# A change to a kernel

A Trainium2 kernel in raw Bass. Each change is traced through the code before it is run; then its result is given, and at the end why.

## The inputs

From the reference program:

~~~python
kernel_name = 'mk_flamingo_gated_d2_seqx_r8_7bd7d8'
~~~

The reference program's inputs, by name, type and shape:

~~~text
x: float32 [4, 256, 256]
ctx_2048: float32 [4, 256, 256]
g_xattn: float32 [2]
g_ffn: float32 [2]
L0_ffn_gate_w: float32 [256, 8]
L0_ffn_w1: float32 [8, 256, 128]
L0_ffn_b1: float32 [8, 128]
L0_ffn_w2: float32 [8, 128, 256]
L0_ffn_b2: float32 [8, 256]
L0_ffn_shared_w1: float32 [256, 256]
L0_ffn_shared_b1: float32 [256]
L0_ffn_shared_w2: float32 [256, 256]
L0_ffn_shared_b2: float32 [256]
L1_ffn_rw1: float32 [256, 128]
L1_ffn_rw2: float32 [128, 8]
L1_ffn_w1: float32 [8, 256, 1024]
L1_ffn_b1: float32 [8, 1024]
L1_ffn_w2: float32 [8, 1024, 256]
L1_ffn_b2: float32 [8, 256]
~~~

## The kernel

This version passes the check below. Parts that the changes do not touch are left out, as marked.

~~~python
from contextlib import ExitStack
import numpy as np
import concourse.bass as bass
from concourse import mybir
F32 = mybir.dt.float32
BF16 = mybir.dt.bfloat16
F16 = mybir.dt.float16
I32 = mybir.dt.int32
U32 = mybir.dt.uint32
ALU = mybir.AluOpType
ACT = mybir.ActivationFunctionType
AX = mybir.AxisListType
P = 128
# ... lines 14 to 17 left out
X_SCALE = 256.0
W_SCALE = 64.0
G_SCALE = 16.0
# ... lines 21 to 25 left out
    def __init__(self, sem, step=1):
        self.sem, self.step, self.n = sem, step, 0
# ... lines 28 to 31 left out
def flamingo(nc, x, ctx, ctx_t, gates2, gate_w, w1a, b1a, w2a, b2a, rw1, rw2, w1d, b1d, w2d, b2d, out):
    N, D = x.shape
    T = N // P
    KC = D // P
    E = gate_w.shape[2]
    B = 4
    S = N // B
    HT = T // 2
    CA = w1a.shape[1]
    with ExitStack() as stack:
        def sb(name, shape, dt):
            return stack.enter_context(nc.sbuf_tensor(name, shape, dt))
        def sem(name):
            return stack.enter_context(nc.semaphore(name))
# ... lines 46 to 48 left out
        HID = w1d.shape[3]
        HC8 = HID // P
        PAIRS = 2 * N
        TILES = PAIRS // P + E - 1
# ... lines 53 to 60 stand in the diff
        def at(kb, shape, dt):
            size = 1
            for n in shape:
                size *= n
            words = size * mybir.dt.size(dt) // 4
            o = int(kb * 256)
            v = arena[:, o:o + words].bitcast(dt) if dt != F32 else arena[:, o:o + words]
            if len(shape) == 1:
                return v
            names = "abcd"[:len(shape)]
            return v.rearrange(f"p ({' '.join(names)}) -> p {' '.join(names)}",
                               **{c: n for c, n in zip(names, shape)})
        X = sb("X", [P, T, D], F32)
        ident = sb("ident", [P, P], F32)
        ident_h = sb("ident_h", [P, P], F16)
# ... lines 76 to 78 left out
        tg = sb("tg", [P, 4], F32)
# ... lines 80 to 100 left out
        after = sb("after", [P, P], F32)
# ... lines 102 to 114 left out
        HV = sb("HV", [P, 2, D], F32)
        NUM = at(88, [D], F32)
        W1 = W1_[:, :].bitcast(F16).rearrange("p (e s k n) -> p e s k n", e=E, s=2, k=KC)
        W2 = at(0, [E, HC8, 2, D], F16)
        STG = sb("STG", [P, 2, HID], F32)
        DHS = at(24, [T, D], F32)
        DHL = at(64, [T, 2, D], F16)
# ... lines 122 to 136 stand in the diff
        RW2 = sb("RW2", [P, 2, E], F16)
        B1D = sb("B1D", [P, E, HC8], F32)
        GB = sb("GB", [P, E, HC8], F32)
# ... lines 140 to 143 left out
        iota_tile = sb("iota_tile", [P, TILES], F32)
# ... lines 145 to 148 left out
        DTOP = sb("DTOP", [P, T, 8], F32)
        DTOPI = sb("DTOPI", [P, T, 8], U32)
        DTOPF = sb("DTOPF", [P, T, 2], F32)
        M01 = at(112.5, [T, 2, E], F32)
# ... lines 153 to 159 left out
        BASE = sb("BASE", [P, E], F32)
        SLOTQ = sb("SLOTQ", [P, T, E], F32)
# ... lines 162 to 168 stand in the diff
        COEF = sb("COEF", [P, T, 3 * E], F32)
        CF = sb("CF", [P, 2, T, E], F32)
        WKD = sb("WKD", [P, 2, T], F32)
# ... lines 172 to 217 left out
        bank = [stack.enter_context(nc.psum_tensor(f"bank{i}", [P, 512], F32)) for i in range(8)]
# ... lines 219 to 295 left out
        s_o_used = sem("attention_used")
# ... lines 297 to 303 stand in the diff
        s_whi = sem("weights_high")
        s_wlo = sem("weights_low")
        s_wlate = sem("late_weights_low")
        s_dconst = sem("d_constants_made")
# ... lines 308 to 310 left out
        s_dhhi = sem("d_ln_high")
        s_dhl = sem("d_ln_split")
# ... lines 313 to 320 left out
        s_m = sem("choice_masks")
# ... lines 322 to 328 stand in the diff
        s_ce_sb = sem("idle_outputs_in_sbuf")
        s_coef = sem("coefficients_ready")
        s_cf_ps = sem("coefficients_transposed")
        s_cf = sem("coefficients_t_in_sbuf")
        s_base = sem("idle_share_product")
        s_base_used = sem("idle_share_added")
        s_xr = [sem(f"tile_rows_landed{i}") for i in range(2)]
        s_xt_ps = sem("tile_rows_transposed")
        s_xt = sem("tile_rows_t_in_sbuf")
        s_dup = sem("tile_up_product")
        s_dadd = sem("tile_up_in_sbuf")
        s_dg = sem("tile_gelu")
        s_dgh = sem("tile_hidden_high")
# ... lines 342 to 351 stand in the diff
        ROUTED = [sum(c < E for _, c in UNITS[:n + 1]) for n in range(2 * CA)]
# ... lines 353 to 355 left out
        BLOCKS = 4 * E
# ... lines 357 to 371 left out
        def _(sp):
            def load_weights(i):
                if i >= 2:
                    sp.wait_ge(s_wlo, i - 1)
                sp.dma_start(STG[:, i % 2], weight_block(i)[0]).then_inc(s_stg[i % 2], 16)
# ... lines 377 to 380 left out
            sp.dma_start(WRAW, w1a.rearrange("p c k h -> p (c k h)")).then_inc(s_wl0, 16)
            sp.dma_start(WRAW2, w2a.rearrange("p c d -> p (c d)")).then_inc(s_wl0, 16)
            sp.dma_start(B9[:, :], b2a).then_inc(s_wl0, 16)
            sp.dma_start(CN, ctx.rearrange("(t p) d -> p t d", p=P)).then_inc(s_ctx, 16)
# ... lines 385 to 392 stand in the diff
                             KS[:, :, k]).then_inc(s_kparts_out, 16)
            sp.wait_ge(s_kparts_out, 16 * KC)
# ... lines 395 to 402 left out
            sp.wait_ge(s_up, 2 * CA)
# ... lines 404 to 406 left out
            def load_minus_max(b):
                sp.wait_ge(s_nms, b + 1)
# ... lines 409 to 417 left out
            for b in range(2, B):
                sp.wait_ge(s_p2, 12 * (b - 1))
# ... lines 420 to 423 left out
            for i in range(MIDDLE, D_BLOCKS[0]):
# ... lines 425 to 454 stand in the diff
        def _(pool):
            nc.gpsimd.memset(ident[:, :], 0.0).then_inc(s_pool, 1)
            nc.gpsimd.memset(neg_half[:, :], -0.5).then_inc(s_const, 1)
            nc.gpsimd.iota(iota_e[:, :], [[1, E]], base=0, channel_multiplier=0,
                           allow_small_or_imprecise_dtypes=True).then_inc(s_const, 1)
            pool.wait_ge(s_pool, 1)
            nc.gpsimd.affine_select(out=ident[:, :], in_=ident[:, :], compare_op=ALU.not_equal,
                                    fill=1.0, base=0, pattern=[[-1, P]],
                                    channel_multiplier=1).then_inc(s_const, 1)
            pool.wait_ge(s_const, 3)
            nc.gpsimd.tensor_copy(ident_h[:, :], ident[:, :]).then_inc(s_const, 1)
            nc.gpsimd.tensor_copy(ident_b[:, :], ident[:, :]).then_inc(s_const, 1)
            nc.gpsimd.memset(HV[:, 0], 0.0).then_inc(s_zero, 1)
            nc.gpsimd.memset(neg_mask[:, :], 0.0).then_inc(s_pool, 1)
            nc.gpsimd.memset(ones[:, :], 1.0).then_inc(s_pool, 1)
            nc.gpsimd.iota(hidden_n[:, :], [[-P, 2]], base=S - 1, channel_multiplier=-1,
                           allow_small_or_imprecise_dtypes=True).then_inc(s_masks, 1)
            nc.gpsimd.memset(floor[:, :], CAUSAL_FILL).then_inc(s_pool, 1)
            pool.wait_ge(s_pool, 4)
            nc.gpsimd.affine_select(out=neg_mask[:, :], in_=neg_mask[:, :], compare_op=ALU.is_ge, fill=NEVER,
                                    base=0, pattern=[[-1, P]], channel_multiplier=1).then_inc(s_masks, 1)
            nc.gpsimd.affine_select(out=after[:, :], in_=ones[:, :], compare_op=ALU.is_gt, fill=0.0,
                                    base=0, pattern=[[-1, P]], channel_multiplier=1).then_inc(s_masks, 1)
            nc.gpsimd.affine_select(out=floor[:, 1:2], in_=floor[:, 1:2], compare_op=ALU.not_equal, fill=-3e38,
                                    base=1 - P, pattern=[[0, 1]], channel_multiplier=1).then_inc(s_masks, 1)
            pool.wait_ge(s_camax, 1)
            nc.gpsimd.partition_all_reduce(camax_all[:, :, :].rearrange("p a b -> p (a b)"),
                                           camax[:, :, :].rearrange("p a b -> p (a b)"), P,
                                           bass.bass_isa.ReduceOp.max).then_inc(s_camax_all, 1)
# ... lines 484 to 489 stand in the diff
                    nc.gpsimd.tensor_tensor(
                        HV[:, i].rearrange("p (h d) -> p h d", h=HEADS),
                        SUFV[:, 2 * b + i].rearrange("p (h d) -> p h d", h=HEADS),
                        WM[:, b % 2, i].unsqueeze(2).broadcast_to([P, HEADS, DH]), ALU.mult).then_inc(s_hv, 1)
# ... lines 494 to 507 left out
            nc.gpsimd.tensor_tensor(KR, CT, KS[:, 0], ALU.subtract).then_inc(s_kr, 1)
# ... lines 509 to 560 left out
            nc.gpsimd.iota(iota_tile[:, :], [[1, TILES]], base=0, channel_multiplier=0,
                           allow_small_or_imprecise_dtypes=True).then_inc(s_dconst, 1)
            nc.gpsimd.iota(iota_full[:, :], [[P, T]], base=0, channel_multiplier=0,
                           allow_small_or_imprecise_dtypes=True).then_inc(s_dconst, 1)
# ... lines 565 to 590 stand in the diff
            act.dma_start(g_raw[:, :], gates2.partition_broadcast(P)).then_inc(s_g, 16)
# ... lines 592 to 594 left out
            nc.scalar.activation(KS[:, 0], CT, ACT.Copy).then_inc(s_khi, 1)
            act.wait_ge(s_g, 16)
            nc.scalar.activation(tg[:, :], g_raw[:, :], ACT.Tanh).then_inc(s_tg, 1)
            act.wait_ge(s_wl0, 80)
            for raw, dst in ((WRAW, W1A[:, 0].rearrange("p c k h -> p (c k h)")),
                             (GWR.rearrange("p k e -> p (k e)"), GWA[:, 0].rearrange("p k e -> p (k e)")),
                             (WRAW2, WRAW2)):
                nc.scalar.activation(dst, raw, ACT.Copy, scale=W_SCALE).then_inc(s_act, 1)
            act.wait_ge(s_act, 3)
            nc.scalar.activation(W2A[:, 0].rearrange("p c d -> p (c d)"), WRAW2, ACT.Copy).then_inc(s_act, 1)
# ... lines 605 to 771 left out
            for t in range(HT, T):
# ... lines 773 to 776 left out
                if t == HT:
                    for src, dst in ((RW1R.rearrange("p k h -> p (k h)"), RW1[:, 0].rearrange("p k h -> p (k h)")),
                                     (RW2R[:, :], RW2[:, 0])):
                        act.wait_ge(s_dw_small, 64)
                        nc.scalar.activation(dst, src, ACT.Copy, scale=W_SCALE).then_inc(s_rwh, 1)
            for j in range(2, 4):
                rows_t_out(j)
            for h in range(2):
                act.wait_ge(s_r, h + 1)
                nc.scalar.activation(R32[:, h * 512:(h + 1) * 512], bank[4 + h][:, :], ACT.Gelu,
                                     scale=1.0 / (X_SCALE * W_SCALE)).then_inc(s_rg, 1)
# ... lines 788 to 790 left out
            nc.scalar.activation(PR[:, :, :], LG[:, :, :], ACT.Exp,
# ... lines 792 to 799 stand in the diff
                            act.wait_ge(s_dadd, UP_BANKS * j + c // 2 + 1)
                        x = GD[:, q, c * P:(c + 1) * P]
                        ins = nc.scalar.activation(x, x, ACT.Gelu, bias=B1D[:, e, c:c + 1],
                                                   scale=1.0 / (X_SCALE * W_SCALE))
                    ins.then_inc(s_dg, 1)
                for hb in range(2):
                    act.wait_ge(s_dg, 2 * j + hb + 1)
                    if not first:
# ... lines 808 to 821 stand in the diff
            for h in range(2):
                pe.wait_ge(s_xq, h + 1)
                v = bank[h][:, :].bitcast(BF16).rearrange("p (k t n) -> p k t n", k=KC, t=HT)
# ... lines 825 to 828 left out
            for t in range(T):
                if t % HT == 0:
                    pe.wait_ge(s_xqt, t // HT + 1)
# ... lines 832 to 1072 left out
            for t in range(T):
                pe.wait_ge(s_rhl, t // HT + 1)
                for n, (a, b) in enumerate(passes):
                    mm = nc.tensor.matmul(bank[6][:, t * E:(t + 1) * E], RHL[:, a, t * P:(t + 1) * P], RW2[:, b],
# ... lines 1077 to 1083 stand in the diff
            for t in range(T - 1):
                nc.tensor.matmul(rank[:, (t + 1) * E:].rearrange("p (t e) -> p t e", e=E), ones_b[:, :],
                                 MSB[:, t:t + 1].broadcast_to([P, T - 1 - t, E]), start=False,
                                 stop=t == T - 2, skip_group_check=True)
            for t in range(T):
# ... lines 1089 to 1114 stand in the diff
            def tile_up(j, q, e, first=False):
                pe.wait_ge(s_xt, j + 1)
                for hb in range(UP_BANKS):
                    if not first:
                        pe.wait_ge(s_dadd, UP_BANKS * j + hb - UP_BANKS + 1)
                    for c in (2 * hb, 2 * hb + 1):
                        o = up_bank[hb][:, (c % 2) * 2 * P:(c % 2 + 1) * 2 * P]
                        for k in range(KC):
                            nc.tensor.matmul(o, W1[:, e, 0, k, c * P:(c + 1) * P],
                                             XT[:, q, k].rearrange("p s n -> p (s n)"),
                                             start=(k == 0), stop=False, skip_group_check=True)
                            mm = nc.tensor.matmul(o[:, 0:P], W1[:, e, 1, k, c * P:(c + 1) * P], XT[:, q, k, 0],
# ... lines 1127 to 1134 stand in the diff
                    pe.wait_ge(s_dgl, 2 * j + hb + 1)
                    for c in range(4 * hb, 4 * hb + 4):
                        nc.tensor.matmul(bank[6 + q][:, :], GDL[:, q, 0, c * P:(c + 1) * P],
                                         W2[:, e, c].rearrange("p s d -> p (s d)"), start=(c == 0), stop=False,
                                         skip_group_check=True)
                        mm = nc.tensor.matmul(bank[6 + q][:, 0:D], GDL[:, q, 1, c * P:(c + 1) * P],
                                              W2[:, e, c, 0], start=False, stop=(c == HC8 - 1),
                                              skip_group_check=True)
                mm.then_inc(s_dd, 1)
            pe.wait_ge(s_eid, 1)
            transpose_tile(0, 0, 0, first=True)
            for j in range(HEAD):
# ... lines 1147 to 1152 stand in the diff
            with pe.Fori(0, LOOPS) as i:
                e_before = expert_of(UNROLL * i + HEAD - 1)
                for r in range(UNROLL):
# ... lines 1156 to 1162 left out
            for j in range(TAIL, TILES):
                e = expert_of(j)
                tile_up(j, j % 2, e)
                if j + 1 < TILES:
                    transpose_tile(j + 1, (j + 1) % 2, (j + 1) // 2)
# ... lines 1168 to 1184 stand in the diff
            def step(instruction):
                dve.wait_ge(s_dve, done.on(instruction))
            def mark(instruction):
                return done.on(instruction)
            def here():
                dve.wait_ge(s_dve, done.n)
            v = nc.vector
            def ln_variance(h, n, size=HT):
# ... lines 1193 to 1199 left out
                v.tensor_scalar(ve[:, ts], mv[:, ts, 1], EPS, None, ALU.add).then_inc(s_ve, 1)
# ... lines 1201 to 1211 left out
            def round_fp8(dst, val, tmp):
                step(round_step(val, tmp))
                step(v.tensor_tensor(val, val, tmp, ALU.add))
                return v.tensor_tensor(dst, val, tmp, ALU.subtract)
            dve.wait_ge(s_const, 3)
# ... lines 1217 to 1222 stand in the diff
            for h in range(2):
# ... lines 1224 to 1483 left out
            v.tensor_tensor(LG[:, :, :], LG[:, :, :], LM[:, :].unsqueeze(2).broadcast_to([P, T, E]),
                            ALU.subtract).then_inc(s_dl, 1)
# ... lines 1486 to 1496 left out
            for k in range(2):
                mark(v.tensor_tensor(M01[:, :, k], iota_e[:, :].unsqueeze(1).broadcast_to([P, T, E]),
                                     DTOPF[:, :, k:k + 1].broadcast_to([P, T, E]), ALU.is_equal))
            here()
            mark(v.tensor_copy(M01B[:, :, :, :].rearrange("p t k e -> p (t k e)"),
# ... lines 1502 to 1511 stand in the diff
            step(v.tensor_tensor_scan(ENDT[:, :], ones[:, 0:E], NT[:, :], 0.0, ALU.mult, ALU.add))
            step(v.tensor_tensor(BASE[:, :], ENDT[:, :], NT[:, :], ALU.subtract))
            step(v.tensor_scalar(BASE[:, :], BASE[:, :], float(P), None, ALU.mult))
            step(v.tensor_tensor(SLOTQ[:, :, :], bank[4][:, 0:T * E].rearrange("p (t e) -> p t e", e=E),
                                 BASE[:, :].unsqueeze(1).broadcast_to([P, T, E]), ALU.add))
            for k in range(2):
# ... lines 1518 to 1540 stand in the diff
                step(v.tensor_tensor(CF[:, k], CF[:, k], ACTV[:, k].unsqueeze(1).broadcast_to([P, T, E]), ALU.mult))
                step(v.tensor_tensor(CF[:, k], CF[:, k], DTOP[:, :, k:k + 1].broadcast_to([P, T, E]), ALU.mult))
# ... lines 1543 to 1546 left out
            v.tensor_tensor(COEF[:, :, 2 * E:3 * E], COEF[:, :, 0:E], SLOTQ[:, :, :], ALU.add).then_inc(s_coef, 1)
            for i in D_BLOCKS[-2:]:
                _, hi, lo = weight_block(i)
# ... lines 1550 to 1564 stand in the diff
                    dve.wait_ge(s_dgl, 2 * j - 2)
                for hb in range(UP_BANKS):
# ... lines 1567 to 1569 left out
                    v.tensor_reduce(half, o, AX.X, ALU.add).then_inc(s_dadd, 1)
            def split_hidden(j, q, hb):
                dve.wait_ge(s_dgh, 2 * j + hb + 1)
# ... lines 1573 to 1592 stand in the diff
                    add_halves(j, q)
# ... lines 1594 to 1621 stand in the diff
    tokens, d = x.shape[0] * x.shape[1], x.shape[2]
    k = d // P
    experts = L0_ffn_gate_w.shape[1]
# ... lines 1625 to 1646 left out
def kernel(**inputs):
    import concourse.bacc as bacc
    from concourse.bass_utils import run_bass_kernel_spmd
    shape = inputs["x"].shape
    nc = bacc.Bacc("TRN2", target_bir_lowering=False, num_devices=1)
    arrays, args = {}, []
    for name, a in lay_out(**{n: np.asarray(a) for n, a in inputs.items()}).items():
        a = np.ascontiguousarray(a)
# ... lines 1655 to 1661 stand in the diff
~~~

## The check

Each version is built for the chip and then run in the instruction-level simulator with its race detector on. The run must end, and the outputs must be finite and agree with the reference within bounds. A version can fail by a data race, a semaphore race, a deadlock, NaN or inf, wrong values, a read of memory that it has not written, or a refusal by the build. The simulator fills memory that was never written with NaN and refuses most reads of bytes that still belong to an earlier tile.

## Change 1, to the kernel above

~~~diff
--- before.py
+++ after.py
@@ -53,8 +53,8 @@
         HEAD, UNROLL = 3, 4
         LOOPS = (TILES - HEAD - 1) // UNROLL
         TAIL = HEAD + UNROLL * LOOPS
-        sorted_rows = nc.dram_tensor("sorted_rows", [TILES * P, D], U32).ap()
-        routed_rows = nc.dram_tensor("routed_rows", [TILES * P, D], F32).ap()
+        ROW = D + E
+        token_rows = nc.dram_tensor("token_rows", [N, ROW], U32).ap()
         k_parts = nc.dram_tensor("k_parts", [3, D, N], BF16).ap()
         W1_ = sb("W1", [P, 64 * 256], F32)
         arena = sb("arena", [P, 113 * 256], F32)
@@ -122,15 +122,37 @@
         DHT = at(16, [KC, 2, N], F16)
         R32 = at(88, [N], F32)
         RHL = at(92, [2, N], F16)
-        GB16 = at(96, [HC8, E, 2 * E], F16)
-        COEF_T = at(98, [N], F32)
-        B24 = at(102, [D], F32)
-        XR = at(104, [2, 2, D], F16)
-        XT = at(106, [2, KC, 2, P], F16)
-        YS = at(108, [2, D], F32)
+        GROUPS, LANE = 4, 32
+        GB16 = at(96, [HC8, E, LANE], F16)
+        COEF_T = at(100, [N], F32)
+        B24 = at(104, [D], F32)
+        BX = at(105, [D], F32)
+        XR = at(106, [2, ROW], U32)
+        XRH = XR.rearrange("p q w -> p (q w)").bitcast(F16).rearrange("p (q w) -> p q w", q=2)[:, :, 0:2 * D]
+        XRG = XR.rearrange("p q w -> p (q w)").bitcast(F32).rearrange("p (q w) -> p q w", q=2)[:, :, D:ROW]
+        XT = at(108.25, [2, KC, 2, P], F16)
+        YS = at(110.25, [2, D], F32)
+        AOH = at(88, [2 * T, P], F16)
+        BOH = at(92, [2 * T, TILES], F16)
+        E01 = at(93, [2 * T, TILES], F32)
+        EOF_ = at(94.5, [TILES, E], F32)
+        GIF = at(95.25, [TILES], F32)
+        SIZ = at(95.375, [TILES], F32)
+        SIF = at(95.5, [TILES], F32)
+        iota_p = sb("iota_p", [P, P], F16)
+        iota_slot = sb("iota_slot", [P, TILES], F32)
+        token1 = sb("token1", [P, T], F32)
+        spare1 = sb("spare1", [P, 1], F32)
+        fold = sb("fold", [P, 2 * E], F32)
+        SMOD = sb("SMOD", [P, 2, T], U32)
+        SMODF = sb("SMODF", [P, 2, T], F32)
+        SDIVF = sb("SDIVF", [P, 2, T], F32)
+        DWE = at(95.75, [T, E], F32)
+        GI = sb("GI", [P, TILES], U32)
+        SI = sb("SI", [P, TILES], U32)
+        WS = sb("WS", [P, 2], F32)
         GD = at(64, [2, HID], F32)
         GDL = at(88, [2, 2, HID], F16)
-        YG = at(72, [T, 2, D], F32)
         RW1R = at(97.5, [KC, P], F32)
         RW1 = at(111, [2, KC, P], F16)
         RW2R = sb("RW2R", [P, E], F32)
@@ -162,7 +184,6 @@
         SLOTM = sb("SLOTM", [P, 2, T, E], F32)
         SLOTF = sb("SLOTF", [P, 2, T], F32)
         SLOT = sb("SLOT", [P, 2, T], U32)
-        EOF_ = sb("EOF", [P, TILES, E], F32)
         EIDF = sb("EIDF", [P, TILES], F32)
         EID = sb("EID", [P, TILES], I32)
         ACTV = sb("ACTV", [P, 2, E], F32)
@@ -297,7 +318,7 @@
         s_hv = sem("hidden_share_ready")
         s_obank = sem("o_banks_cleared")
         s_zero = sem("zeros_made")
-        s_fill = sem("sorted_rows_cleared")
+        s_fill = sem("spare_rows_cleared")
         s_dw_small = sem("d_small_weights_landed")
         s_stg = [sem(f"weights_landed{i}") for i in range(2)]
         s_wscaled = sem("weights_scaled")
@@ -322,7 +343,17 @@
         s_rank = sem("ranks_counted")
         s_slot = sem("slots_ready")
         s_eid = sem("tile_experts_ready")
-        s_scat = sem("rows_scattered")
+        s_onehot = sem("slot_one_hots_ready")
+        s_inv = sem("slot_tokens_product")
+        s_gi = sem("slot_rows_ready")
+        s_dwe = sem("expert_weights_of_tokens")
+        s_rows = sem("token_rows_stored")
+        s_fold = sem("group_fold_made")
+        s_cg = sem("idle_outputs_by_group")
+        s_cg_sb = sem("idle_outputs_by_group_in_sbuf")
+        s_ws = sem("tile_row_weights")
+        s_ysa = sem("tile_output_low_weighted")
+        s_sc = sem("tile_output_added")
         s_gb = sem("gelu_of_b1")
         s_gb16 = sem("gelu_of_b1_spread")
         s_ce = sem("idle_outputs_product")
@@ -342,10 +373,6 @@
         s_dgl = sem("tile_hidden_split")
         s_dd = sem("tile_down_product")
         s_ys = sem("tile_output_in_sbuf")
-        s_yst = [sem(f"tile_output_stored{i}") for i in range(2)]
-        s_yg = [sem(f"routed_rows_gathered{t}") for t in range(T)]
-        s_xout = sem("out_tile_ready")
-        s_out_ready = sem("out_ready")
         s_out = sem("out_stored")
         block = stack.enter_context(nc.Block())
         UNITS = [(h, c) for h in range(2) for c in [*range(E, CA), *range(E)]]
@@ -385,8 +412,7 @@
             for i in range(2):
                 load_weights(i)
             sp.wait_ge(s_zero, 1)
-            sp.dma_start(sorted_rows.rearrange("(t p) d -> p t d", p=P),
-                         HV[:, 0].bitcast(U32).unsqueeze(1).broadcast_to([P, TILES, D])).then_inc(s_fill, 16)
+            sp.dma_start(out[N:N + P, :], HV[:, 0]).then_inc(s_fill, 16)
             sp.wait_ge(s_kparts, 1)
             for k in range(KC):
                 sp.dma_start(k_parts[:, k * P:(k + 1) * P, :].rearrange("s p n -> p s n"),
@@ -425,30 +451,17 @@
                 load_weights(i)
             for i in D_BLOCKS:
                 load_weights(i)
-            sp.wait_ge(s_scat, 16 * 2 * T)
-            def load_tile(j, q, first=False):
-                if not first:
-                    sp.wait_ge(s_xt_ps, j - 1)
-                sp.dma_start(XR[:, q].rearrange("p s d -> p (s d)").bitcast(U32),
-                             sorted_rows[bass.ds(j * P, P), :]).then_inc(s_xr[q], 16)
-            def store_tile(j, q):
-                sp.wait_ge(s_ys, j + 1)
-                sp.dma_start(routed_rows[bass.ds(j * P, P), :], YS[:, q]).then_inc(s_yst[q], 16)
-            for j in range(4):
-                load_tile(j, j % 2, first=j < 2)
-            store_tile(0, 0)
-            with sp.Fori(0, LOOPS) as i:
-                for r in range(UNROLL):
-                    load_tile(UNROLL * i + HEAD + r + 1, r % 2)
-                    store_tile(UNROLL * i + HEAD + r - 2, (r + 1) % 2)
-            for j in range(TAIL, TILES):
-                if j + 1 < TILES:
-                    load_tile(j + 1, (j + 1) % 2)
-                store_tile(j - 2, j % 2)
-            for j in range(TILES - 2, TILES):
-                store_tile(j, j % 2)
+            for h in range(2):
+                sp.wait_ge(s_dhl, HT * (h + 1))
+                sp.wait_ge(s_dhhi, HT * (h + 1))
+                sp.dma_start(token_rows[h * HT * P:(h + 1) * HT * P, 0:D].rearrange("(t p) w -> p t w", p=P),
+                             DHL[:, h * HT:(h + 1) * HT].rearrange("p t s d -> p t (s d)").bitcast(U32)
+                             ).then_inc(s_rows, 16)
+            sp.wait_ge(s_dwe, 1)
+            sp.dma_start(token_rows[:, D:ROW].rearrange("(t p) e -> p t e", p=P),
+                         DWE[:, :, :].bitcast(U32)).then_inc(s_rows, 16)
             for t in range(T):
-                sp.wait_ge(s_xout, t + 1)
+                sp.wait_ge(s_base_used, t + 1)
                 sp.dma_start(out[t * P:(t + 1) * P, :], X[:, t, :]).then_inc(s_out, 16)
             sp.wait_ge(s_out, 16 * T)
         @block.gpsimd
@@ -484,6 +497,8 @@
             def hidden_share(b):
                 pool.wait_ge(s_wm, b + 1)
                 pool.wait_ge(s_suf, T // 2)
+                if b == 0:
+                    pool.wait_ge(s_fill, 16)
                 if b:
                     pool.wait_ge(s_o_used, 2 * b)
                 for i in range(2):
@@ -565,26 +580,43 @@
             nc.gpsimd.tensor_copy(ones_b[:, :], ones[:, :]).then_inc(s_dconst, 1)
             nc.gpsimd.affine_select(out=before_b[:, :], in_=ones[:, :], compare_op=ALU.is_gt, fill=0.0,
                                     base=0, pattern=[[1, P]], channel_multiplier=-1).then_inc(s_dconst, 1)
+            nc.gpsimd.iota(iota_p[:, :], [[1, P]], base=0, channel_multiplier=0,
+                           allow_small_or_imprecise_dtypes=True).then_inc(s_dconst, 1)
+            nc.gpsimd.iota(iota_slot[:, :], [[P, TILES]], base=0, channel_multiplier=0,
+                           allow_small_or_imprecise_dtypes=True).then_inc(s_dconst, 1)
+            nc.gpsimd.iota(token1[:, :], [[P, T]], base=1, channel_multiplier=1,
+                           allow_small_or_imprecise_dtypes=True).then_inc(s_dconst, 1)
+            nc.gpsimd.iota(spare1[:, :], [[1, 1]], base=N + 1, channel_multiplier=1,
+                           allow_small_or_imprecise_dtypes=True).then_inc(s_dconst, 1)
             estimate_rstd(11, 3, 2)
             for i in D_BLOCKS[:-2]:
                 weights_low(i)
-            pool.wait_ge(s_fill, 16)
-            pool.wait_ge(s_slot, 1)
-            pool.wait_ge(s_dhl, T)
-            pool.wait_ge(s_dhhi, T)
-            for t in range(T):
-                for k in range(2):
-                    pool.indirect_dma_start(sorted_rows[:, :],
-                                            bass.IndirectOffsetOnAxis(ap=SLOT[:, k, t:t + 1], axis=0),
-                                            DHL[:, t].rearrange("p s d -> p (s d)").bitcast(U32), None
-                                            ).then_inc(s_scat, 16)
-            for q in range(2):
-                pool.wait_ge(s_yst[q], 16 * ((TILES + 1 - q) // 2))
-            for t in range(T):
-                for k in range(2):
-                    pool.indirect_dma_start(YG[:, t, k], None, routed_rows[:, :],
-                                            bass.IndirectOffsetOnAxis(ap=SLOT[:, k, t:t + 1], axis=0)
-                                            ).then_inc(s_yg[t], 16)
+            def gather_rows(j):
+                if j >= 2:
+                    pool.wait_ge(s_xt_ps, j - 1)
+                    pool.wait_ge(s_ws, j - 1)
+                pool.indirect_dma_start(XR[:, j % 2], None, token_rows[:, :],
+                                        bass.IndirectOffsetOnAxis(ap=GI[:, j:j + 1], axis=0)
+                                        ).then_inc(s_xr[j % 2], 16)
+            def add_to_out(j):
+                pool.wait_ge(s_ys, j + 1)
+                if j:
+                    pool.wait_ge(s_sc, 16 * j)
+                else:
+                    pool.wait_ge(s_gi, 2)
+                    pool.wait_ge(s_out, 16 * T)
+                    pool.wait_ge(s_fill, 16)
+                pool.indirect_dma_start(out[:, :], bass.IndirectOffsetOnAxis(ap=SI[:, j:j + 1], axis=0),
+                                        YS[:, j % 2], None, compute_op=ALU.add).then_inc(s_sc, 16)
+            pool.wait_ge(s_rows, 16 * 3)
+            pool.wait_ge(s_gi, 1)
+            for j in range(3):
+                gather_rows(j)
+            for j in range(TILES):
+                if j + 3 < TILES:
+                    gather_rows(j + 3)
+                add_to_out(j)
+            pool.wait_ge(s_sc, 16 * TILES)
         @block.scalar
         def _(act):
             act.dma_start(CT, ctx_t).then_inc(s_ct, 16)
@@ -792,8 +824,13 @@
                                  scale=1.0 / (G_SCALE * W_SCALE)).then_inc(s_ex, 1)
             for i in D_BLOCKS[3:]:
                 weights_split(i)
-            def tile_gelu(j, q, first=False):
+            def tile_gelu(j, q, m, first=False):
                 e = act.value_load(EID[0:1, bass.ds(j, 1)], min_val=0, max_val=E - 1)
+                act.wait_ge(s_xr[q], 16 * m + 16)
+                if not first:
+                    act.wait_ge(s_ysa, j - 1)
+                    act.wait_ge(s_ys, j - 1)
+                nc.scalar.activation(WS[:, q:q + 1], XRG[:, q, bass.ds(e, 1)], ACT.Copy).then_inc(s_ws, 1)
                 for hb in range(2):
                     for c in range(4 * hb, 4 * hb + 4):
                         if c % 2 == 0:
@@ -808,14 +845,26 @@
                         act.wait_ge(s_dd, j - 1)
                     nc.scalar.activation(GDL[:, q, 0, hb * 512:(hb + 1) * 512], GD[:, q, hb * 512:(hb + 1) * 512],
                                          ACT.Copy, scale=G_SCALE).then_inc(s_dgh, 1)
+            def low_out(j, q, first=False):
+                act.wait_ge(s_dd, j + 1)
+                act.wait_ge(s_ws, j + 1)
+                if not first:
+                    act.wait_ge(s_sc, 16 * (j - 1))
+                nc.scalar.activation(YS[:, q], bank[6 + q][:, D:2 * D], ACT.Copy,
+                                     scale=WS[:, q:q + 1]).then_inc(s_ysa, 1)
             act.wait_ge(s_eid, 1)
             for j in range(HEAD):
-                tile_gelu(j, j % 2, first=j < 2)
+                tile_gelu(j, j % 2, j // 2, first=j < 2)
+                if j:
+                    low_out(j - 1, (j - 1) % 2, first=True)
             with act.Fori(0, LOOPS) as i:
                 for r in range(UNROLL):
-                    tile_gelu(UNROLL * i + HEAD + r, (HEAD + r) % 2)
+                    tile_gelu(UNROLL * i + HEAD + r, (HEAD + r) % 2, UNROLL // 2 * i + (HEAD + r) // 2)
+                    low_out(UNROLL * i + HEAD + r - 1, (HEAD + r - 1) % 2)
             for j in range(TAIL, TILES):
-                tile_gelu(j, j % 2)
+                tile_gelu(j, j % 2, j // 2)
+                low_out(j - 1, (j - 1) % 2)
+            low_out(TILES - 1, (TILES - 1) % 2)
         @block.tensor
         def _(pe):
             pe.wait_ge(s_const, 5)
@@ -1077,7 +1126,7 @@
                                           start=(n == 0), stop=(n == 2))
             mm.then_inc(s_dlg, 1)
             pe.wait_ge(s_m, 1)
-            pe.wait_ge(s_dconst, 4)
+            pe.wait_ge(s_dconst, 8)
             rank = bank[4][:, 0:T * E]
             nc.tensor.matmul(rank, before_b[:, :], MSB[:, :, :].rearrange("p t e -> p (t e)"),
                              start=True, stop=False, skip_group_check=True)
@@ -1089,26 +1138,51 @@
                 mm = nc.tensor.matmul(bank[5][:, 0:2 * E], ones_b[:, :],
                                       M01B[:, t].rearrange("p k e -> p (k e)"), start=t == 0, stop=t == T - 1)
             mm.then_inc(s_rank, 1)
-            pe.wait_ge(s_gb16, 2)
-            experts = list(range(E // 2, E)) + list(range(E // 2))
-            for n, e in enumerate(experts):
-                if n == E // 2:
-                    pe.wait_ge(s_wlo, BLOCKS - 2)
-                    pe.wait_ge(s_wlate, 2)
-                for c in range(HC8):
-                    for s in range(2):
-                        mm = nc.tensor.matmul(bank[7][0:2 * E, 0:D], GB16[:, c, e], W2[:, e, c, s],
-                                              start=(n == 0 and c == 0 and s == 0),
-                                              stop=(n == E - 1 and c == HC8 - 1 and s == 1))
-            mm.then_inc(s_ce, 1)
+            pe.wait_ge(s_onehot, 3)
+            for i in range(2 * T):
+                mm = nc.tensor.matmul(bank[6][:, 0:TILES], AOH[:, i], BOH[:, i], start=i == 0, stop=i == 2 * T - 1)
+            mm.then_inc(s_inv, 1)
+            def idle_outputs():
+                pe.wait_ge(s_gb16, 2)
+                pe.wait_ge(s_wlo, BLOCKS - 2)
+                pe.wait_ge(s_wlate, 2)
+                for n in range(E // GROUPS):
+                    for c in range(HC8):
+                        for s in range(2):
+                            for g in range(GROUPS):
+                                e = E // GROUPS * g + n
+                                mm = nc.tensor.matmul(bank[7][LANE * g:LANE * (g + 1), 0:D], GB16[:, c, e], W2[:, e, c, s],
+                                                 start=(n == 0 and c == 0 and s == 0),
+                                                 stop=(n == 1 and c == HC8 - 1 and s == 1),
+                                                 skip_group_check=True)
+                                if e == E - 1 and c == HC8 - 1 and s == 1:
+                                    mm.then_inc(s_cg, 1)
+            def transpose_coefficients():
+                pe.wait_ge(s_coef, 1)
+                for t in range(T):
+                    mm = nc.tensor.transpose(bank[1 if t < HT else 6][0:3 * E, (t % HT) * P:(t % HT + 1) * P],
+                                             COEF[:, t], ident[:, :])
+                mm.then_inc(s_cf_ps, 1)
+            def fold_groups():
+                pe.wait_ge(s_fold, 1)
+                pe.wait_ge(s_cg_sb, 1)
+                nc.tensor.matmul(bank[7][0:2 * E, D:2 * D], fold[:, :], BX[:, :], start=True, stop=True).then_inc(s_ce, 1)
+            def idle_shares():
+                pe.wait_ge(s_ce_sb, 1)
+                pe.wait_ge(s_cf, 2)
+                for t in range(T):
+                    if t >= 4:
+                        pe.wait_ge(s_base_used, t - 3)
+                    nc.tensor.matmul(bank[7 if t % 4 < 2 else 1][:, t % 2 * D:(t % 2 + 1) * D],
+                                     COEF_T[0:3 * E, t * P:(t + 1) * P], B24[0:3 * E, :], start=True, stop=True).then_inc(s_base, 1)
             def transpose_tile(j, q, m, first=False):
                 pe.wait_ge(s_xr[q], 16 * m + 16)
                 if not first:
                     pe.wait_ge(s_xt, j - 1)
-                v = bank[q][:, :].bitcast(F16)[:, 0:4 * P].rearrange("p (k s n) -> p k s n", k=KC, s=2)
+                v = bank[0][:, :].bitcast(F16)[:, q * 4 * P:(q + 1) * 4 * P].rearrange("p (k s n) -> p k s n", k=KC, s=2)
                 for k in range(KC):
                     for s in range(2):
-                        mm = nc.tensor.transpose(v[:, k, s], XR[:, q, s, k * P:(k + 1) * P], ident_h[:, :])
+                        mm = nc.tensor.transpose(v[:, k, s], XRH[:, q, s * D + k * P:s * D + (k + 1) * P], ident_h[:, :])
                 mm.then_inc(s_xt_ps, 1)
             def expert_of(j):
                 return pe.value_load(EID[0:1, bass.ds(j, 1)], min_val=0, max_val=E - 1)
@@ -1127,8 +1201,10 @@
                                                   start=False, stop=(k == KC - 1), skip_group_check=True)
                     mm.then_inc(s_dup, 1)
             def tile_down(j, q, e, first=False):
+                if first and q == 0:
+                    pe.wait_ge(s_cf, 2)
                 if first and q:
-                    pe.wait_ge(s_ce_sb, 1)
+                    pe.wait_ge(s_base_used, T)
                 if not first:
                     pe.wait_ge(s_ys, j - 1)
                 for hb in range(2):
@@ -1147,6 +1223,12 @@
                 e = expert_of(j)
                 tile_up(j, j % 2, e, first=j == 0)
                 transpose_tile(j + 1, (j + 1) % 2, (j + 1) // 2, first=j == 0)
+                if j == 0:
+                    idle_outputs()
+                    transpose_coefficients()
+                    fold_groups()
+                if j == 1:
+                    idle_shares()
                 if j:
                     tile_down(j - 1, (j - 1) % 2, e_before, first=True)
                 e_before = e
@@ -1168,17 +1250,6 @@
                 tile_down(j - 1, (j - 1) % 2, e_before)
                 e_before = e
             tile_down(TILES - 1, (TILES - 1) % 2, e_before)
-            pe.wait_ge(s_coef, 1)
-            for t in range(T):
-                mm = nc.tensor.transpose(bank[2 + t // 4][0:3 * E, (t % 4) * P:(t % 4 + 1) * P], COEF[:, t],
-                                         ident[:, :])
-            mm.then_inc(s_cf_ps, 1)
-            pe.wait_ge(s_cf, 2)
-            for t in range(T):
-                if t >= 2:
-                    pe.wait_ge(s_base_used, t - 1)
-                nc.tensor.matmul(bank[4 + t % 2][:, 0:D], COEF_T[0:3 * E, t * P:(t + 1) * P], B24[0:3 * E, :],
-                                 start=True, stop=True).then_inc(s_base, 1)
         @block.vector
         def _(dve):
             done = Count(s_dve)
@@ -1217,6 +1288,8 @@
             with nc.allow_low_precision("ones and zeros"):
                 v.tensor_reduce(select[:, :], ident[0:3 * (E + 1), 0:3 * (E + 1)].rearrange("p (s e) -> p e s", s=3),
                                 AX.X, ALU.add).then_inc(s_sel, 1)
+            v.tensor_reduce(fold[:, :], ident[:, :].rearrange("p (g m) -> p m g", g=GROUPS)[:, 0:2 * E], AX.X,
+                            ALU.add).then_inc(s_fold, 1)
             dve.wait_ge(s_ct, 16)
             v.tensor_reduce(camax[:, :, :], CT.rearrange("p k (t n) -> p k t n", t=T), AX.X, ALU.max,
                             apply_absolute_value=True).then_inc(s_camax, 1)
@@ -1502,10 +1575,19 @@
                                M01[:, :, :, :].rearrange("p t k e -> p (t k e)")))
             v.tensor_tensor(MSB[:, :, :], M01[:, :, 0], M01[:, :, 1], ALU.add).then_inc(s_m, 1)
             here()
+            for k in range(2):
+                mark(v.tensor_scalar(WKD[:, k], DTOP[:, :, k], tg[:, 3:4], 1.0 / (G_SCALE * W_SCALE),
+                                     ALU.mult, ALU.mult))
+            here()
+            for k in range(2):
+                mark(v.tensor_tensor(SLOTM[:, k], M01[:, :, k], WKD[:, k].unsqueeze(2).broadcast_to([P, T, E]), ALU.mult))
+            here()
+            v.tensor_tensor(DWE[:, :, :], SLOTM[:, 0], SLOTM[:, 1], ALU.add).then_inc(s_dwe, 1)
+            dve.wait_ge(s_dwe, 1)
             dve.wait_ge(s_rank, 1)
             step(v.tensor_copy(NE01[:, :, :].rearrange("p k e -> p (k e)"), bank[5][:, 0:2 * E]))
             step(v.tensor_tensor(NE[:, :], NE01[:, 0], NE01[:, 1], ALU.add))
-            dve.wait_ge(s_dconst, 4)
+            dve.wait_ge(s_dconst, 8)
             step(v.tensor_tensor(USED[:, :, :], NE[:, :].unsqueeze(2).broadcast_to([P, E, T]),
                                  iota_full[:, :].unsqueeze(1).broadcast_to([P, E, T]), ALU.is_gt))
             step(v.tensor_reduce(NT[:, :], USED[:, :, :], AX.X, ALU.add))
@@ -1518,23 +1600,39 @@
                 mark(v.tensor_tensor(SLOTM[:, k], M01[:, :, k], SLOTQ[:, :, :], ALU.mult))
             here()
             step(v.tensor_reduce(SLOTF[:, :, :], SLOTM[:, :, :, :], AX.X, ALU.add))
-            v.tensor_copy(SLOT[:, :, :], SLOTF[:, :, :]).then_inc(s_slot, 1)
-            step(v.tensor_tensor(EOF_[:, :, :], iota_tile[:, :].unsqueeze(2).broadcast_to([P, TILES, E]),
+            step(v.tensor_copy(SLOT[:, :, :], SLOTF[:, :, :]))
+            step(v.tensor_scalar(SMOD[:, :, :], SLOT[:, :, :], P - 1, None, ALU.bitwise_and))
+            step(v.tensor_copy(SMODF[:, :, :], SMOD[:, :, :]))
+            step(v.tensor_tensor(SDIVF[:, :, :], SLOTF[:, :, :], SMODF[:, :, :], ALU.subtract))
+            flat2 = lambda a: a[:, :, :].rearrange("p k t -> p (k t)")
+            step(v.tensor_tensor(E01, iota_slot[:, :].unsqueeze(1).broadcast_to([P, 2 * T, TILES]),
+                                 flat2(SDIVF).unsqueeze(2).broadcast_to([P, 2 * T, TILES]), ALU.is_equal))
+            v.tensor_tensor(AOH, iota_p[:, :].unsqueeze(1).broadcast_to([P, 2 * T, P]),
+                            flat2(SMODF).unsqueeze(2).broadcast_to([P, 2 * T, P]), ALU.is_equal).then_inc(s_onehot, 1)
+            for k in range(2):
+                v.tensor_tensor(BOH[:, k * T:(k + 1) * T], E01[:, k * T:(k + 1) * T],
+                                token1[:, :].unsqueeze(2).broadcast_to([P, T, TILES]), ALU.mult).then_inc(s_onehot, 1)
+            step(v.tensor_tensor(EOF_, iota_tile[:, :].unsqueeze(2).broadcast_to([P, TILES, E]),
                                  ENDT[:, :].unsqueeze(1).broadcast_to([P, TILES, E]), ALU.is_ge))
-            step(v.tensor_reduce(EIDF[:, :], EOF_[:, :, :], AX.X, ALU.add))
+            step(v.tensor_reduce(EIDF[:, :], EOF_, AX.X, ALU.add))
             step(v.tensor_scalar(EIDF[:, :], EIDF[:, :], float(E - 1), None, ALU.min))
             v.tensor_copy(EID[:, :], EIDF[:, :]).then_inc(s_eid, 1)
+            dve.wait_ge(s_inv, 1)
+            slot_token1 = bank[6][:, 0:TILES]
+            step(v.tensor_scalar(GIF, slot_token1, -1.0, 0.0, ALU.add, ALU.max))
+            v.tensor_copy(GI[:, :], GIF).then_inc(s_gi, 1)
+            step(v.tensor_scalar(SIZ, slot_token1, 0.0, spare1[:, 0:1], ALU.is_equal, ALU.mult))
+            step(v.scalar_tensor_tensor(out=SIF, in0=slot_token1, scalar=-1.0, in1=SIZ,
+                                        op0=ALU.add, op1=ALU.add))
+            v.tensor_copy(SI[:, :], SIF).then_inc(s_gi, 1)
             dve.wait_ge(s_gb, 1)
             step(v.tensor_scalar(GBH[:, :, :], GB[:, :, :], G_SCALE, None, ALU.mult))
             step(v.scalar_tensor_tensor(out=GBL[:, :, :], in0=GB[:, :, :], scalar=G_SCALE, in1=GBH[:, :, :],
                                         op0=ALU.mult, op1=ALU.subtract))
             step(v.memset(GB16.rearrange("p c e x -> p (c e x)").bitcast(F32), 0.0))
             for s, part in enumerate((GBH, GBL)):
-                spread = GB16.rearrange("p c e x -> p c (e x)")[:, :, s * E::2 * E + 1]
+                spread = GB16.rearrange("p c e x -> p c (e x)")[:, :, s * E::LANE + 1]
                 v.tensor_copy(spread, part[:, :, :].rearrange("p e c -> p c e")).then_inc(s_gb16, 1)
-            for k in range(2):
-                mark(v.tensor_scalar(WKD[:, k], DTOP[:, :, k], tg[:, 3:4], 1.0 / (G_SCALE * W_SCALE),
-                                     ALU.mult, ALU.mult))
             step(v.tensor_scalar(ACTV[:, :, :], NE01[:, :, :], 0.0, None, ALU.is_gt))
             for k in range(2):
                 step(v.tensor_scalar(CF[:, k], M01[:, :, k], -1.0, 1.0, ALU.mult, ALU.add))
@@ -1550,15 +1648,28 @@
                 dve.wait_ge(s_whi, i + 1)
                 v.tensor_tensor(lo, STG[:, i % 2].rearrange("p (c d) -> p c d", d=D), hi,
                                 ALU.subtract).then_inc(s_wlate, 1)
-            dve.wait_ge(s_ce, 1)
-            v.tensor_scalar(B24[0:2 * E, :], bank[7][0:2 * E, 0:D], 1.0 / (G_SCALE * W_SCALE), None,
-                            ALU.mult).then_inc(s_ce_sb, 1)
+            def idle_outputs_out():
+                dve.wait_ge(s_cg, 1)
+                v.tensor_scalar(BX[:, :], bank[7][:, 0:D], 1.0 / (G_SCALE * W_SCALE), None,
+                                ALU.mult).then_inc(s_cg_sb, 1)
+                dve.wait_ge(s_cf_ps, 1)
+                for h in range(2):
+                    v.tensor_copy(COEF_T[0:3 * E, h * 512:(h + 1) * 512], bank[(1, 6)[h]][0:3 * E, :]
+                                  ).then_inc(s_cf, 1)
+                dve.wait_ge(s_ce, 1)
+                v.tensor_copy(B24[0:2 * E, :], bank[7][0:2 * E, D:2 * D]).then_inc(s_ce_sb, 1)
+            def add_idle_shares():
+                for t in range(T):
+                    dve.wait_ge(s_base, t + 1)
+                    v.scalar_tensor_tensor(out=X[:, t], in0=bank[7 if t % 4 < 2 else 1][:, t % 2 * D:(t % 2 + 1) * D],
+                                           scalar=tg[:, 3:4], in1=X[:, t], op0=ALU.mult,
+                                           op1=ALU.add).then_inc(s_base_used, 1)
             def rows_t(j, q, first=False):
                 dve.wait_ge(s_xt_ps, j + 1)
                 if not first:
                     dve.wait_ge(s_dup, UP_BANKS * (j - 1))
                 v.tensor_copy(XT[:, q].rearrange("p k s n -> p (k s n)"),
-                              bank[q][:, :].bitcast(F16)[:, 0:4 * P]).then_inc(s_xt, 1)
+                              bank[0][:, :].bitcast(F16)[:, q * 4 * P:(q + 1) * 4 * P]).then_inc(s_xt, 1)
             def add_halves(j, q, first=False):
                 if not first:
                     dve.wait_ge(s_dgh, 2 * j - 2)
@@ -1573,20 +1684,22 @@
                 hi, lo = (GDL[:, q, s, hb * 512:(hb + 1) * 512] for s in range(2))
                 v.scalar_tensor_tensor(out=lo, in0=GD[:, q, hb * 512:(hb + 1) * 512], scalar=G_SCALE, in1=hi,
                                        op0=ALU.mult, op1=ALU.subtract).then_inc(s_dgl, 1)
-            def tile_out(j, q, m, first=False):
-                dve.wait_ge(s_dd, j + 1)
-                if not first:
-                    dve.wait_ge(s_yst[q], 16 * m)
-                v.tensor_reduce(YS[:, q], bank[6 + q][:, :].rearrange("p (s d) -> p d s", s=2), AX.X,
-                                ALU.add).then_inc(s_ys, 1)
+            def tile_out(j, q):
+                dve.wait_ge(s_ysa, j + 1)
+                v.scalar_tensor_tensor(out=YS[:, q], in0=bank[6 + q][:, 0:D], scalar=WS[:, q:q + 1], in1=YS[:, q],
+                                       op0=ALU.mult, op1=ALU.add).then_inc(s_ys, 1)
             rows_t(0, 0, first=True)
             for j in range(HEAD):
                 add_halves(j, j % 2, first=j < 2)
                 rows_t(j + 1, (j + 1) % 2, first=j == 0)
                 for hb in range(2):
                     split_hidden(j, j % 2, hb)
+                if j == 0:
+                    idle_outputs_out()
+                if j == 1:
+                    add_idle_shares()
                 if j:
-                    tile_out(j - 1, (j - 1) % 2, 0, first=True)
+                    tile_out(j - 1, (j - 1) % 2)
             with dve.Fori(0, LOOPS) as i:
                 for r in range(UNROLL):
                     j, q = UNROLL * i + HEAD + r, (HEAD + r) % 2
@@ -1594,28 +1707,15 @@
                     rows_t(j + 1, 1 - q)
                     for hb in range(2):
                         split_hidden(j, q, hb)
-                    tile_out(j - 1, 1 - q, UNROLL // 2 * i + (HEAD + r - 1) // 2)
+                    tile_out(j - 1, 1 - q)
             for j in range(TAIL, TILES):
                 add_halves(j, j % 2)
                 if j + 1 < TILES:
                     rows_t(j + 1, (j + 1) % 2)
                 for hb in range(2):
                     split_hidden(j, j % 2, hb)
-                tile_out(j - 1, (j - 1) % 2, (j - 1) // 2)
-            tile_out(TILES - 1, (TILES - 1) % 2, (TILES - 1) // 2)
-            dve.wait_ge(s_cf_ps, 1)
-            for h in range(2):
-                v.tensor_copy(COEF_T[0:3 * E, h * 512:(h + 1) * 512], bank[2 + h][0:3 * E, :]).then_inc(s_cf, 1)
-            for t in range(T):
-                dve.wait_ge(s_base, t + 1)
-                v.scalar_tensor_tensor(out=X[:, t], in0=bank[4 + t % 2][:, 0:D], scalar=tg[:, 3:4], in1=X[:, t],
-                                       op0=ALU.mult, op1=ALU.add).then_inc(s_base_used, 1)
-            for t in range(T):
-                dve.wait_ge(s_yg[t], 32)
-                step(v.scalar_tensor_tensor(out=X[:, t], in0=YG[:, t, 0], scalar=WKD[:, 0, t:t + 1], in1=X[:, t],
-                                            op0=ALU.mult, op1=ALU.add))
-                v.scalar_tensor_tensor(out=X[:, t], in0=YG[:, t, 1], scalar=WKD[:, 1, t:t + 1], in1=X[:, t],
-                                       op0=ALU.mult, op1=ALU.add).then_inc(s_xout, 1)
+                tile_out(j - 1, (j - 1) % 2)
+            tile_out(TILES - 1, (TILES - 1) % 2)
 def lay_out(x, ctx_2048, g_xattn, g_ffn, L0_ffn_gate_w, L0_ffn_w1, L0_ffn_b1, L0_ffn_w2, L0_ffn_b2,
             L0_ffn_shared_w1, L0_ffn_shared_b1, L0_ffn_shared_w2, L0_ffn_shared_b2,
             L1_ffn_rw1, L1_ffn_rw2, L1_ffn_w1, L1_ffn_b1, L1_ffn_w2, L1_ffn_b2):
@@ -1655,7 +1755,8 @@
         arrays[f"in_{name}_dram"] = a
         args.append(nc.dram_tensor(f"in_{name}_dram", a.shape, mybir.dt.from_np(a.dtype),
                                    kind="ExternalInput").ap())
-    args.append(nc.dram_tensor("out_dram", (shape[0] * shape[1], shape[2]), F32, kind="ExternalOutput").ap())
+    tokens = shape[0] * shape[1]
+    args.append(nc.dram_tensor("out_dram", (tokens + P, shape[2]), F32, kind="ExternalOutput").ap())
     flamingo(nc, *args)
     result = run_bass_kernel_spmd(nc, [arrays], core_ids=[0])
-    return result.results[0]["out_dram"].reshape(shape)
+    return result.results[0]["out_dram"][:tokens].reshape(shape)
~~~

### Trace

1. Hunks in order.
   - `sorted_rows`/`routed_rows` become `token_rows`, of width `ROW = D + E`.
   - The arena is re-laid: `GB16`, `COEF_T`, `B24`, `BX`, `XR`, `XT`, `YS`, the one-hots and `DWE`.
   - Semaphores are swapped.
   - SP fills the spare `out` rows, stores token rows, and stores `X` on `s_base_used`.
   - Pool adds iotas, gathers by `GI` and does an accumulating scatter by `SI`.
   - ACT adds `WS` and `low_out`.
   - PE adds the inverse product in bank 6, grouped idle outputs in bank 7, and coefficient transposes in banks 1 and 6. It also adds the fold in bank 7 and idle shares in banks 7 and 1. Tile transposes now all use bank 0.
   - DVE adds `fold`, `DWE`, one-hots, `GI`/`SI`, `idle_outputs_out` and `add_idle_shares`, and has a new `tile_out`.
   - The output gets P extra rows.

2. Sizes follow from the old layout: `COEF_T` took 4 KiB, so N=1024 and T=8. D=256, KC=2, E=8, HC8=8 and HID=1024. TILES=23, HEAD=3, LOOPS=4, TAIL=19.

3. Does the arena overlap itself?
   - `GB16` is 8·8·32·2 = 4096 B, 96 to 100. `COEF_T` is 100 to 104, `B24` 104 to 105, `BX` 105 to 106.
   - `XR` is 2·264·4 = 2112 B, ending at 108.0625. `XT` is 108.25 to 110.25, `YS` ends at 112.25, `M01` is 112.5 to 113.
   - `AOH` is 88 to 92, `BOH` ends at 92.72, `E01` runs 93 to 94.44, `EOF_` ends at 95.22, and `DWE` is 95.75 to 96.

   These late buffers are disjoint. Which earlier phase holds 100 to 106 when `B24`'s b2 rows are loaded is in left-out lines.

4. `GDL` (88 to 96) covers the one-hots and `DWE`. `tile_gelu(0)` first waits on `s_xr[0]`. That gather follows `pool.wait_ge(s_rows, 48)` (`DWE` stored) and `s_gi` 1 (after `s_inv`). The write to `GDL[:, 1]` for tile 1 needs `s_dadd`, later on DVE than the reads of `SIF`. `GD` over `DHL` is closed by the same `s_rows` count of 48, the full total of three DMAs.

5. Are W1 and W2 complete before `tile_up(0)`, now that PE's wait on `s_wlo` comes after it? `tile_up` waits on `s_xt`, which DVE raises after its two late low halves. Those use the last staging loads, and the final load waited for `s_wlo` of 30. DVE also waited `s_whi, i + 1` for the last block. The chain reaches every block.

6. Inverse map. `token1` is 1+p+128t, at most 1024, exact in F16. `AOH[:, i]` selects slot mod 128 and `BOH[:, i]` the tile, with i = k·T+t on both sides. An empty slot gives 0, so `SIF` = −1 + (N+1+p) = N+p, a distinct spare row. One tile holds one expert, so no token repeats in one DMA; the Trainium skill's page on DMA requires unique destination indices. `s_sc` waits serialise the accumulates.

7. Spare rows and `out`. The fill reads `HV[:, 0]`, and `hidden_share(0)` now waits on `s_fill`. `add_to_out(0)` waits on `s_out` 128 and `s_fill` 16, so every accumulated row has landed.

8. Gather ring. `gather_rows(2)` needs `s_xt_ps`≥1 and `s_ws`≥1, and both tile 0 events precede any need for tile 2. `gather_rows(3)` needs 2 and 2. At j=10, both counts must reach 9, meaning tile 8 has left `XR[0]`. At j=22 the count is 21, tile 20. Reuse is covered.

9. Deadlock through `YS`? `low_out(2)` waits `s_sc`≥16. `add_to_out(0)` needs `s_ys`≥1 and all `X` stores. Those need `add_idle_shares` at DVE j=1, ahead of `tile_out(0)`, and `idle_shares` at PE j=1, ahead of `tile_down(0)`. Nothing there waits for `s_sc`. For j=21, `low_out` needs 320, adds 0 to 19, whose gathers are already issued. Loop indices: m = 2i + (3+r)//2 equals j//2. No cycle appears.

10. Bank 0 holds both transpose halves. Can `transpose_tile(j+1)` write it during `rows_t(j)`? `tile_up(j)` stands before it on PE and waits `s_xt, j + 1`, so the read has ended. The shared bank is safe here.

11. Bank 7 grouped product. Groups write partitions 0, 32, 64, 96, one quadrant each, and `start` comes once per quadrant. The spread step of 33 puts 8 elements at e·32+e+8s. `fold[p, m]` is 1 where p mod 32 = m. The fold product waits for `s_cg_sb`, and `idle_shares` waits for `s_ce_sb`. These bank 7 accesses are in series.

12. Coefficients: DVE reads bank 1, then bank 6. PE waits `s_cf` 2 before `idle_shares` and before `tile_down(0)`. `tile_down(1)` waits for `s_base_used` 8. ACT's `low_out` read and DVE's `tile_out` read of one bank are chained by `s_ysa`, and the next PE write by `s_ys`.

13. `idle_shares` by hand, target `bank[7 if t % 4 < 2 else 1][:, t % 2 * D:...]`:
    - t=0: bank 7 columns 0–255, `s_base`=1. DVE may now read them.
    - t=1: bank 7 columns 256–511. `if t >= 4` is false, so there is no wait.

    Does any line hold PE's t=1 write until DVE's t=0 read ends? DVE passes `dve.wait_ge(s_base, 1)` at once, and PE does not look at `s_base_used`. Both touch bank 7 on all 128 partitions. The columns are disjoint, but the Trainium skill's PSUM page says a TensorE write and a VectorE access in one bank and quadrant collide even at disjoint columns, and asks for a guard by bank.

14. The pattern recurs. t=3 writes bank 1 while t=2 may be read. At t=4 the wait is `s_base_used`≥1, which ends only the read of t=0, so the read of t=1 in bank 7 can meet the write of t=4. At t=7, a wait of 4 leaves t=6's read of bank 1 free. The removed loop used `bank[4 + t % 2]` and waited `t - 1`, one share per bank, so it lacked this.

15. `bitwise_and` on U32 with 127: values stay below 2944, and raw-bit mode is exact. How the builder encodes the immediate is not shown. `WS` reads XR's F32 view at column D+e, finite for every gathered row.

16. Weighing: data reuse, counts and values close on the printed lines. The unclosed item is the PE write against the DVE read in bank 7 from t=0/1 on, unordered on every schedule. The expected first failure is a PSUM bank conflict in `idle_shares`. The remaining doubt is whether the detector treats disjoint columns of a bank as a conflict, plus the unseen early use of the arena at 100 to 106.

Verdict before the run: it fails with a data race (chance of passing: 36 in 100).

### Result

The version failed with a data race.

~~~text
PsumBankConflict: PSUM bank conflict (core 0): DVE READ(bank7) and the earlier PE WRITE(bank7) both use PSUM bank 7, partitions 0-31, and nothing orders them: the earlier instruction is PE instruction #1487 and engine DVE is only synchronized with PE instructions through #1486.
Prior Instruction I-4464 :  PE Matmult out=[dt.float32@bank7_set+256:[[512, 128], [1, 256]]] in=[dt.float32@arena_set+26624:[[28928, 24], [1, 256]], dt.float32@arena_set+25728:[[28928, 24], [1, 128]]] start_tensor_calc=True stop_tensor_calc=True tile_size=(32, 128) tile_position=(0, 0)  update:S[idle_share_product]++1
Current Instruction I-8368 : DVE TensorScalarPtr wait:S[idle_share_product]>=1 out=[dt.float32@X_set:[[2048, 128], [1, 256]]] in=[dt.float32@bank7_set:[[512, 128], [1, 256]], dt.float32@tg_set+3:[[4, 128], [1, 1]], dt.float32@X_set:[[2048, 128], [1, 256]]] op0=AluOpType.mult reverse0=False op1=AluOpType.add reverse1=False apply_transpose=False is_tensor_scalar_addr=False is_scalar_tensor_tensor=True is_tensor_tensor_scan=False negate_second_output=False  update:S[idle_share_added]++1
~~~

## Trying a fix

Steps 13 and 14 found it. PE #1487 (I-4464, bank7+256) is the t=1 share; DVE I-8368 reads the t=0 share at bank7+0, synchronized only through #1486. A repair must guard whole banks at every t, including t=3, 4 and 7.

~~~diff
--- before.py
+++ after.py
@@ -1172,7 +1172,7 @@
                 pe.wait_ge(s_cf, 2)
                 for t in range(T):
-                    if t >= 4:
-                        pe.wait_ge(s_base_used, t - 3)
-                    nc.tensor.matmul(bank[7 if t % 4 < 2 else 1][:, t % 2 * D:(t % 2 + 1) * D],
+                    if t >= 2:
+                        pe.wait_ge(s_base_used, t - 1)
+                    nc.tensor.matmul(bank[1 if t % 2 else 7][:, 0:D],
                                      COEF_T[0:3 * E, t * P:(t + 1) * P], B24[0:3 * E, :], start=True, stop=True).then_inc(s_base, 1)
             def transpose_tile(j, q, m, first=False):
@@ -1662,5 +1662,5 @@
                 for t in range(T):
                     dve.wait_ge(s_base, t + 1)
-                    v.scalar_tensor_tensor(out=X[:, t], in0=bank[7 if t % 4 < 2 else 1][:, t % 2 * D:(t % 2 + 1) * D],
+                    v.scalar_tensor_tensor(out=X[:, t], in0=bank[1 if t % 2 else 7][:, 0:D],
                                            scalar=tg[:, 3:4], in1=X[:, t], op0=ALU.mult,
                                            op1=ALU.add).then_inc(s_base_used, 1)
~~~

Neighbouring shares now use banks 7 and 1 in turn. The write of share t waits for s_base_used of t-1, so the read of t-2 in its bank has ended. The first two writes stay covered by s_ce_sb and s_cf, and no wait looks ahead of DVE, so no deadlock appears. The remaining risk is a later fault that this stop hid, in the gather, the accumulating scatter or the re-laid arena. Chance of passing: 77 in 100.

The patched version passed the check.

The pass confirms that alternating banks 7 and 1, with a wait of `t - 1` from t=2, removes the conflict, and that no fault hidden behind it shows in the simulator; the patched version was not run on a chip. The patch cures the fault. It gives up the packing of two shares per bank, and PE may run two shares ahead of DVE's reads instead of four. The printed code shows no other place to mend.

## Why change 1 failed

The deciding rule is the Trainium skill's PSUM page, confirmed by the message: order engines by bank and quadrant, not by address. The page reports collisions measured at disjoint columns and wrong data in colliding reads, so an actual overlap would harm a chip too (not run). Before the change, `bank[4 + t % 2]` held one share, and a wait of `t - 1` ended its read before the bank was rewritten.

The trace in hindsight. The forecast was right. Step 13 decided it, and step 14's t=4 and t=7 cases are the same fault; the patched version closes both with one share per bank and the wait of `t - 1`.

The result settles the doubt of step 16: the detector does count disjoint columns of a bank. The pass, in the simulator only, shows no failure from the arena at 100 to 106 (step 3, left-out lines) or the `bitwise_and` immediate (step 15). Step 10 is shown by printed lines for HEAD and TAIL; for the `pe.Fori` body it rested on left-out lines.

To carry over. When a change packs two results into one PSUM bank, check that each access by one engine is ordered, before or after, against every access by another engine to the same bank and 32-partition quadrant, whatever columns are used.
